# A change to a kernel

A Trainium2 kernel in Tile. Each change is traced through the code before it is run; then its result is given, and at the end why.

## The inputs

From the reference program:

~~~python
kernel_name = 'mk_xattn_ffn_d1_seqx_r2_9b4629'
~~~

The reference program's inputs, by name, type and shape:

~~~text
x: float32 [8, 1024, 512]
ctx_768: float32 [8, 64, 384]
L0_xattn_Wq: float32 [512, 512]
L0_xattn_Wk: float32 [384, 512]
L0_xattn_Wv: float32 [384, 512]
L0_xattn_Wo: float32 [512, 512]
L0_xattn_bo: float32 [512]
L0_ffn_w_gate: float32 [2048, 512]
L0_ffn_w_up: float32 [2048, 512]
L0_ffn_w_down: float32 [512, 2048]
~~~

## The kernel

This version passes the check below. Parts that the changes do not touch are left out, as marked.

~~~python
from contextlib import ExitStack
import concourse.bass as bass
import concourse.tile as tile
from concourse import mybir
from concourse.bass import ts
from concourse.masks import make_identity
from concourse._compat import with_exitstack
F32 = mybir.dt.float32
BF16 = mybir.dt.bfloat16
U16 = mybir.dt.uint16
FP8 = mybir.dt.float8e4
AF = mybir.ActivationFunctionType
ALU = mybir.AluOpType
AX = mybir.AxisListType
PSUM = bass.MemoryType.PSUM
ET = mybir.EngineType
ALL = {ET.PE, ET.Activation, ET.DVE, ET.Pool, ET.SP}
P = 128
HEADS = 8
EPS = 1e-5
CLIP = 1e-5
MAGIC = 12582912.0
# ... lines 23 to 37 left out
):
    nc = tc.nc
    B, S, D = x.shape
    L, C = context.shape[1:]
    FF = w_gate.shape[0]
    ND = D // P
    NC = C // P
    NF = FF // P
    NS = FF // 512
    BL = B * L
    NT = S // P
    NQ = NT // 2
    NU = B * NT
    LEAD = 6
    HALF = FF // 2
    assert D == 512 and L * 2 == P and D == HEADS * 64 and BL == 512
    const = ctx.enter_context(tc.tile_pool(name="const", bufs=1))
    apool = ctx.enter_context(tc.tile_pool(name="apool", bufs=1))
    small = ctx.enter_context(tc.tile_pool(name="small", bufs=4))
    fpool = ctx.enter_context(tc.tile_pool(name="fpool", bufs=2))
    psum = ctx.enter_context(tc.tile_pool(name="psum", bufs=1, space=PSUM))
    ctx.enter_context(tc.manual_schedule(engines=ALL))
    rounds = {"product": [6, 7], "bank": [0, 1, 2, 3, 4, 5], "x": [6], "z": [7], "y": [7]}
    def next_bank(kind, name):
        n = rounds[kind].pop(0)
        rounds[kind].append(n)
        return psum.tile([P, 512], F32, tag=f"bank_{n}", name=name)
    def product(name):
        return next_bank("product", name)
    def bank(name):
        return next_bank("bank", name)
    def transposed(name):
        return bank(name).rearrange("p (n m) -> p n m", n=ND)
    ident = const.tile([P, P], F32, name="ident")
    make_identity(nc, ident)
    magic = const.tile([P, 1], F32, name="magic")
    nc.vector.memset(magic, MAGIC)
    minus_magic = const.tile([P, 1], F32, name="minus_magic")
    nc.vector.memset(minus_magic, -MAGIC)
    neg_half = const.tile([P, 3], F32, name="neg_half")
    nc.gpsimd.memset(neg_half, -0.5)
    wq_t = const.tile([P, ND, D], F32, name="wq_t")
    wo_sb = const.tile([P, ND, D], F32, name="wo_sb")
    bo_sb = const.tile([P, D], F32, name="bo_sb")
    k_t = const.tile([P, ND, BL], F32, name="k_t")
    v_t = const.tile([P, ND, BL], F32, name="v_t")
    wg_t = const.tile([P, NF, ND // 2, P], U16, name="wg_t")
    arena = const.tile([P, 2 * ND * FF], BF16, name="arena")
# ... lines 86 to 92 left out
    )
    def every_other(pairs, e):
        return pairs.bitcast(FP8).rearrange("p (m e) -> p e m", e=2)[:, e]
    def in_chunks(whole):
        return whole.rearrange("q (c p e) -> q c e p", p=P, e=2)
    def as_chunks(row):
        return row.rearrange("q (c e p) -> q c e p", p=P, e=2)
    score_rooms = [const.tile([P, ND, 512], F32, name=f"score_w_{i}") for i in range(3)]
    value_rooms = [const.tile([P, ND, D], F32, name=f"value_w_{i}") for i in range(3)]
    x_room = const.tile([P, 12 * D], F32, name="x_room")
    ones = x_room[:, 10 * D :][:, :P]
    nc.vector.memset(ones, 1.0)
    ln_room = const.tile([P, 4 * D], F32, name="ln_room")
    room = const.tile([P, 6 * D * 2], F32, name="room")
    h_rooms = [room[:, ts(i, 2 * D)] for i in range(3)]
    hq_rooms = [room[:, 6 * D + i * D :][:, :D].bitcast(BF16) for i in range(2)]
# ... lines 109 to 112 left out
    LATE = NU - 10
# ... lines 114 to 116 left out
    w_step = const.tile([P, 3], F32, name="w_step")
    w_scale = const.tile([P, 3], F32, name="w_scale")
    x_in = x.rearrange("b (p q r) d -> b q p r d", p=P, q=NQ)
    x_out = out.rearrange("b (p q r) d -> b q p r d", p=P, q=NQ)
    x_tiles = {}
    def load_x(pair):
        t = x_room[:, ts(pair % 6, 2 * D)].rearrange("p (r d) -> p r d", r=2)
        nc.sync.dma_start(out=t, in_=x_in[pair // NQ, pair % NQ])
        x_tiles[pair] = t
    def x_tile(i):
        return x_tiles[i // 2][:, i % 2, :]
    at = 0
    def early(*shape):
        nonlocal at
        n = 2 * shape[0] * shape[1]
        t = arena[:, at : at + n].bitcast(F32).rearrange("p (n d) -> p n d", n=shape[0])
        at += n
        return t
# ... lines 135 to 139 left out
    def transpose_context(c):
        held["context", c] = pt = transposed(f"ctx_tp_{c}")
        for k in range(NC):
            n, d = (0, k) if c == NC else (1 + k, c)
            nc.tensor.transpose(pt[:, k, :], ctx_sb[:, n, ts(d, P)], ident)
    def copy_context(c, copy):
        frm = held["context", c][:, :NC, :]
        if c == NC:
            copy(ctx_t[:, :, : 2 * L], frm)
        else:
            copy(ctx_t[:, c, 2 * L :], frm.rearrange("p n m -> p (n m)"))
    early_cols, late_cols = slice(0, 2 * L), slice(2 * L, BL)
    def project_context(w_sb, j, cols, name):
        pm = bank(f"{name}_{j}")[:, : cols.stop - cols.start]
        for c in range(NC):
            nc.tensor.matmul(
                pm, lhsT=w_sb[:, c, ts(j, P)], rhs=ctx_t[:, c, cols],
                start=(c == 0), stop=(c == NC - 1),
            )
        held[name, j] = pm
    def copy_projected(to, j, cols, name, copy):
        copy(to[:, j, cols], held[name, j])
    def transpose_wq(j):
        held["wq", j] = pt = transposed(f"wq_tp_{j}")
        for n in range(ND):
            nc.tensor.transpose(pt[:, n, :], wq_sb[:, n, ts(j, P)], ident)
    def centre_wq(j):
        row = held["wq", j].rearrange("p n m -> p (n m)")
        st = small.tile([P, 6], F32, tag="st", name=f"st_wq_{j}")
        nc.vector.bn_stats(st, row)
        mv = small.tile([P, 2], F32, tag="mv", name=f"mv_wq_{j}", bufs=8)
        nc.vector.bn_aggr(mv, st)
        nc.vector.tensor_scalar(wq_t[:, j, :], row, mv[:, 0:1], 0.125, ALU.subtract, ALU.mult)
    score_w, value_w = {}, {}
    held = {}
    def score_products(two, c):
        for b in (2 * two, 2 * two + 1):
            score_w[b] = score_rooms[b % 3]
        pm = [bank(f"score_ps_{two}_{c}_{h}") for h in range(2)]
# ... lines 179 to 185 left out
        held["score", c] = pm
    def score_copies(two, c, h, copy):
        frm = held["score", c][h].rearrange("p (j b l) -> p b j l", j=ND, b=2)
        for b in range(2):
            to = score_w[2 * two + b][:, c, :].rearrange("p (j h l) -> p h j l", j=ND, h=2)
            copy(to[:, h], frm[:, b])
    def value_products(two, j):
        for b in (2 * two, 2 * two + 1):
            value_w[b] = value_rooms[b % 3]
        pm = [bank(f"value_ps_{two}_{j}_{h}") for h in range(2)]
        for h in range(2):
            rows = slice(64 * h, 64 * h + 64)
            nc.tensor.matmul(
                pm[h], lhsT=v_t[rows, j, ts(two, 2 * L)], rhs=wo_sb[rows, j, :],
                start=True, stop=True,
            )
        held["value", j] = pm
    def value_copies(two, j, h, copy):
        for b in range(2):
            to = value_w[2 * two + b][64 * h : 64 * h + 64, j, :]
            frm = held["value", j][h][64 * b : 64 * b + 64, :]
            if j == 0 and h == 0:
                nc.vector.tensor_tensor(to, frm, bo_sb[64 * b : 64 * b + 64, :], ALU.add)
            else:
                copy(to, frm)
    def mean_var(src, name, to=None):
        st = small.tile([P, 6], F32, tag="st", name=f"st_{name}")
        nc.vector.bn_stats(st, src)
        if to is None:
            to = small.tile([P, 2], F32, tag="mv", name=f"mv_{name}", bufs=8)
        nc.vector.bn_aggr(to, st)
        return to
    def inverse_std(var, name):
        n = var.shape[1]
        ve = small.tile([P, n], F32, tag=f"ve_{n}", name=f"ve_{name}")
        nc.gpsimd.tensor_scalar(ve, var, EPS, 1.0, ALU.add, ALU.mult)
        rs = small.tile([P, n], F32, tag=f"rs_{n}", name=f"rs_{name}", bufs=8)
        nc.gpsimd.tensor_tensor(rs, ve, neg_half[:, :n], ALU.pow)
        return rs
    def norm_stats(*tiles):
        tiles = [t for t in tiles if t]
        n = len(tiles)
        mv = small.tile([P, n, 2], F32, tag=f"mv_{n}", name=f"mv_{tiles[0].name}", bufs=8)
        for i, t in enumerate(tiles):
            t.x = x_tile(t.i)
            t.mv = mean_var(t.x, t.name, mv[:, i, :])
        rs = inverse_std(mv[:, :, 1], tiles[0].name)
        for i, t in enumerate(tiles):
            t.rs = rs[:, i : i + 1]
    def act_scale(am, steps, name, dq=None):
        step = small.tile([P, 1], F32, tag="step", name=f"step_{name}")
        nc.vector.tensor_scalar(step, am, CLIP, 1.0 / 127.0, ALU.max, ALU.mult)
        scale = small.tile([P, 1], F32, tag="scale", name=f"scale_{name}")
        nc.vector.reciprocal(scale, step)
        if dq is None:
            dq = small.tile([P, 2], F32, tag="dq", name=f"dq_{name}")
        n = steps.shape[1]
        nc.vector.tensor_scalar(dq[:, :n], steps, step, None, ALU.mult)
        return scale, dq
    def split(src, name, room):
        halves = apool.tile([P, 2, D], U16, tag=f"{room}2", name=f"split_{name}")
        nc.gpsimd.tensor_copy(halves, src.bitcast(U16).rearrange("p (d h) -> p h d", h=2))
        halves_t = apool.tile([P, 2 * ND, P], U16, tag=f"{room}2_t", name=f"split_t_{name}")
        nc.sync.dma_start_transpose(out=halves_t, in_=halves.rearrange("p h d -> p (h d)"))
        return halves_t
    def join(copy, halves_t, name):
        whole = apool.tile(
            [P, ND, P], F32, tag=f"{name[0]}_t", name=f"{name[0]}_t_{name}", bufs=2
        )
        copy(
            whole.rearrange("p c t -> p (c t)").bitcast(U16).rearrange("p (m h) -> p h m", h=2),
            halves_t.rearrange("p (h c) t -> p h (c t)", h=2),
        )
        return whole
    class Attention:
        def __init__(self, i):
            self.i, self.b, self.name = i, i // NT, f"a{i}"
        def transpose_x(self):
            self.x = x_tile(self.i)
            self.pt = transposed(f"x_tp_{self.name}")
            for c in range(ND):
                nc.tensor.transpose(self.pt[:, c, :], self.x[:, ts(c, P)], ident)
        def copy_x(self):
            self.x_t = apool.tile([P, ND, P], F32, tag="x_t", name=f"x_t_{self.name}", bufs=2)
            nc.scalar.copy(self.x_t, self.pt)
        def split_x(self):
            self.x = x_tile(self.i)
            self.x2_t = split(self.x, f"x_{self.name}", "x")
        def join_x(self):
            self.x_t = join(nc.scalar.copy, self.x2_t, f"x_{self.name}")
        def split_p(self, room="p"):
            self.p2_t = split(self.p.rearrange("p h l -> p (h l)"), f"p_{self.name}", room)
        def join_p(self, copy):
            self.p_t = join(copy, self.p2_t, f"p_{self.name}")
        def scores(self, chunks):
            if chunks[0] == 0:
                self.pm = product(f"scores_{self.name}")
            for c in chunks:
                nc.tensor.matmul(
                    self.pm, lhsT=self.x_t[:, c, :], rhs=score_w[self.b][:, c, :],
                    start=(c == 0), stop=(c == ND - 1),
                )
        def new_p(self):
            self.p = apool.tile([P, HEADS, L], F32, tag="p", name=f"p_{self.name}", bufs=2)
        def less_maximum(self, scores=None):
            if scores is None:
                scores = self.pm.rearrange("p (h l) -> p h l", h=HEADS)
                self.new_p()
            pm = scores
            mx = small.tile([P, HEADS], F32, tag="mx", name=f"mx_{self.name}")
            nc.vector.tensor_reduce(mx, pm, AX.X, ALU.max)
            nc.vector.tensor_tensor(
                self.p, pm, mx.unsqueeze(2).to_broadcast([P, HEADS, L]), ALU.subtract
            )
        def exponentials(self):
            nc.scalar.activation(self.p, self.p, AF.Exp, scale=self.rs)
        def sums(self):
            sm = small.tile([P, HEADS], F32, tag="sm", name=f"sm_{self.name}")
            nc.vector.tensor_reduce(sm, self.p, AX.X, ALU.add)
            self.rc = small.tile([P, HEADS], F32, tag="rc", name=f"rc_{self.name}")
            nc.vector.reciprocal(self.rc, sm)
        def probabilities(self):
            rc = self.rc.unsqueeze(2).to_broadcast([P, HEADS, L])
            nc.gpsimd.tensor_tensor(self.p, self.p, rc, ALU.mult)
        def transpose_p(self):
            self.pt = transposed(f"p_tp_{self.name}")
            p = self.p.rearrange("p h l -> p (h l)")
            for j in range(ND):
                nc.tensor.transpose(self.pt[:, j, :], p[:, ts(j, P)], ident)
        def copy_p(self):
            self.p_t = apool.tile([P, ND, P], F32, tag="p_t", name=f"p_t_{self.name}", bufs=2)
            nc.scalar.copy(self.p_t, self.pt)
        def output(self, chunks):
            if chunks[0] == 0:
                self.pm = product(f"attn_{self.name}")
            for j in chunks:
                nc.tensor.matmul(
                    self.pm, lhsT=self.p_t[:, j, :], rhs=value_w[self.b][:, j, :],
                    start=(j == 0), stop=(j == ND - 1),
                )
        def residual(self):
            nc.vector.tensor_tensor(self.x, self.pm, self.x, ALU.add)
    def block(w, i, j):
        return w[:, ts(i, 2), ts(j, 2 * P)]
    def weight_sums(w, sums, which=(1, 3, 2, 4)):
        w11, w12, w21, w22 = (block(w, i, j) for i in range(2) for j in range(2))
        for n in which:
            to, plus, less = {
                1: (sums[0], w12, w11), 2: (sums[1], w22, sums[0]),
                3: (w12, w22, w12), 4: (sums[2], w21, sums[1]),
            }[n]
            nc.gpsimd.tensor_tensor(to, plus, less, ALU.subtract)
    class Seven:
        def __init__(self, name, lefts, w, sums):
            self.name, self.lefts, self.w, self.sums, self.banks = name, lefts, w, sums, {}
        def left(self, t, i):
            return self.lefts[t][:, ts(i, 2), :]
        def add(self):
            p11, p12, p21, p22 = (self.left(t, i) for t in range(2) for i in range(2))
            s1, s2, s3, s4 = block_sums
            nc.gpsimd.tensor_tensor(s1, p21, p22, ALU.add)
            nc.gpsimd.tensor_tensor(s2, s1, p11, ALU.subtract)
            nc.gpsimd.tensor_tensor(s3, p11, p21, ALU.subtract)
            nc.gpsimd.tensor_tensor(s4, p12, s2, ALU.subtract)
        def product(self, which):
            s1, s2, s3, s4 = block_sums
            p, w, first = {
                "x1": (self.left(0, 0), block(self.w, 0, 0), True),
                "x2": (s2, self.sums[1], False),
                "x3": (s3, block(self.w, 0, 1), False),
                "x4": (self.left(1, 1), self.sums[2], False),
                "z1": (s1, self.sums[0], True),
                "z2": (s4, block(self.w, 1, 1), False),
                "y": (self.left(0, 1), block(self.w, 1, 0), True),
            }[which]
            if first:
                self.banks[which[0]] = next_bank(which[0], f"{which[0]}_{self.name}")
            pm = self.banks[which[0]][:, : 2 * P]
            for c in range(2):
                nc.tensor.matmul(
                    pm, lhsT=p[:, c, :], rhs=w[:, c, :], start=first and c == 0,
                    stop=c == 1, skip_group_check=not first,
                )
            return pm
    class Pair:
        def __init__(self, i):
            self.tiles = att[2 * i], att[2 * i + 1]
            self.b, self.name = self.tiles[0].b, f"pair{i}"
        def start_scores(self):
            lefts = [t.x_t for t in self.tiles]
            self.seven = Seven(f"s_{self.name}", lefts, score_w[self.b], score_sums)
        def start_output(self):
            lefts = [t.p_t for t in self.tiles]
            self.seven = Seven(f"o_{self.name}", lefts, value_w[self.b], value_sums)
# ... lines 380 to 382 left out
        }
        def scores(self, which):
            pm = self.seven.product(which)
            if which == "y":
                for t in self.tiles:
                    t.new_p()
            t, n = self.places[which]
            to = self.tiles[t].p.rearrange("p h l -> p (h l)")[:, ts(n, 2 * P)]
            if which in ("y", "x2", "z1", "x4"):
                return lambda: nc.scalar.copy(to, pm)
            return lambda: nc.vector.tensor_tensor(to, to, pm, ALU.add)
        def output(self, which):
            pm = self.seven.product(which)
            t, n = self.places[which]
            to = self.tiles[t].x[:, ts(n, 2 * P)]
            return lambda: nc.vector.tensor_tensor(to, to, pm, ALU.add)
    class FeedForward:
        def __init__(self, i):
            self.i, self.name = i, f"f{i}"
            self.last = i == NU - 1
        def normalise(self):
            self.ln = ln_room[:, ts(self.i % 2, D)]
            nc.vector.tensor_scalar(
                self.ln, self.x, self.mv[:, 0:1], self.rs, ALU.subtract, ALU.mult
            )
        def scale_x(self):
            am = small.tile([P, 1], F32, tag="am", name=f"am_x_{self.name}")
            nc.vector.tensor_reduce(am, self.ln, AX.X, ALU.max, apply_absolute_value=True)
            late = late_dq[:, ts(self.i % 8, 2)] if self.i >= LATE else None
            self.scale, self.dq = act_scale(am, w_step[:, 0:2], f"x_{self.name}", late)
        def quantise_x(self):
            self.round_x()
            self.shrink_x()
            self.turn_x()
        def round_x(self):
            nc.scalar.activation(self.ln, self.ln, AF.Identity, bias=magic, scale=self.scale)
        def shrink_x(self):
            self.xq = fpool.tile([P, D], BF16, tag="xq", name=f"xq_{self.name}", bufs=1)
            nc.gpsimd.tensor_scalar(
                as_chunks(self.xq), in_chunks(self.ln), -MAGIC, 1.0, ALU.add, ALU.mult
            )
        def turn_x(self):
            if self.i >= LATE:
                self.xq_t = late_xq_t[:, ts(self.i % 8, ND), :]
            else:
                self.xq_t = fpool.tile([P, ND, P], BF16, tag="xq_t", name=f"xq_t_{self.name}")
            nc.sync.dma_start_transpose(out=self.xq_t, in_=self.xq)
        def gate_up(self, s):
            if s == 0:
                self.h, self.ps = [], {}
                n = 4 if self.last else 2
                self.am = small.tile([P, n], F32, tag="am_h", name=f"am_h_{self.name}")
            if s % 2 == 0:
                self.h.append(h_rooms[(2 * self.i + s // 2) % 3])
            pg = bank(f"g_{self.name}_{s}")
            pu = bank(f"u_{self.name}_{s}")
            for ps, w_t in ((pg, wg_t), (pu, wu_t)):
                for c in range(ND):
                    rhs = w_t[:, ts(s, 4), c // 2, :].bitcast(FP8)
                    nc.tensor.matmul(
                        ps, lhsT=self.xq_t[:, c, :],
                        rhs=rhs.rearrange("p n (f e) -> p n e f", e=2)[:, :, c % 2],
                        start=(c == 0), stop=(c == ND - 1),
                    )
            self.ps[s] = pg, pu
        def intermediate(self, s):
            self.gated(s)
            self.largest(s)
        def gated(self, s):
            pg, pu = self.ps[s]
            h = self.h[s // 2]
            sg = ln_room[:, 2 * D + s % 2 * D :][:, :D]
            nc.scalar.activation(sg, pg, AF.Silu, scale=self.dq[:, 0:1])
            nc.vector.scalar_tensor_tensor(
                h[:, ts(s % 2, 512)], pu, self.dq[:, 1:2], sg, ALU.mult, ALU.mult
            )
        def largest(self, s):
            h = self.h[s // 2]
            if self.last:
                part = h[:, ts(s % 2, 512)]
                nc.vector.tensor_reduce(
                    self.am[:, s : s + 1], part, AX.X, ALU.max, apply_absolute_value=True
                )
            elif s % 2 == 1:
                nc.vector.tensor_reduce(
                    self.am[:, s // 2 : s // 2 + 1], h, AX.X, ALU.max, apply_absolute_value=True
                )
        def scale_h(self):
            am = small.tile([P, 1], F32, tag="am", name=f"am_{self.name}")
            nc.vector.tensor_reduce(am, self.am, AX.X, ALU.max)
            self.scale, self.dq = act_scale(am, w_step[:, 2:3], f"h_{self.name}")
        def quantise_h(self, i):
            self.hq_t = hq_t_rooms[self.i % 2]
            h, hq = self.h[i], hq_rooms[i]
            nc.scalar.activation(h, h, AF.Identity, bias=magic, scale=self.scale)
            nc.gpsimd.tensor_scalar(as_chunks(hq), in_chunks(h), -MAGIC, 1.0, ALU.add, ALU.mult)
            nc.sync.dma_start_transpose(out=self.hq_t[:, ts(i, NF // 2), :], in_=hq)
        def output(self):
            pm = product(f"down_{self.name}")
            for f in range(NF):
                nc.tensor.matmul(
                    pm, lhsT=self.hq_t[:, f, :], rhs=every_other(wd_t[:, f // 2, :], f % 2),
                    start=(f == 0), stop=(f == NF - 1),
                )
            nc.vector.scalar_tensor_tensor(
                self.x, pm, self.dq[:, 0:1], self.x, ALU.mult, ALU.add
            )
            pair = self.i // 2
            if self.i == NU - 2:
                nc.sync.dma_start(out=x_out[pair // NQ, pair % NQ][:, 0, :], in_=self.x)
            elif self.i % 2 == 1:
                nc.sync.dma_start(out=x_out[pair // NQ, pair % NQ], in_=x_tiles[pair])
        def quantise_h_last(self):
            self.hq_t = last_hq_t
            h = self.h[0]
            for q in range(2):
                nc.scalar.activation(
                    h[:, ts(q, 512)], h[:, ts(q, 512)], AF.Identity, bias=magic, scale=self.scale
                )
            nc.vector.tensor_scalar(self.h[1], self.h[1], self.scale, MAGIC, ALU.mult, ALU.add)
            nc.vector.tensor_scalar(
                as_chunks(hq_rooms[1]), in_chunks(self.h[1]), -MAGIC, 1.0, ALU.add, ALU.mult
            )
            for q in range(2):
                nc.gpsimd.tensor_scalar(
                    as_chunks(hq_rooms[0][:, ts(q, 512)]), in_chunks(h[:, ts(q, 512)]),
                    -MAGIC, 1.0, ALU.add, ALU.mult,
                )
            for i in (1, 0):
                nc.sync.dma_start_transpose(
                    out=self.hq_t[:, ts(i, NF // 2), :], in_=hq_rooms[i]
                )
        def output_last(self):
            pm = [product(f"down_{self.name}_{n}")[:, : D // 2] for n in range(2)]
            halves = list(range(NF // 2, NF)), list(range(NF // 2))
            for part in halves:
                for n in range(2):
                    for f in part:
                        rhs = every_other(wd_t[:, f // 2, ts(n, D // 2)], f % 2)
                        nc.tensor.matmul(
                            pm[n], lhsT=self.hq_t[:, f, :], rhs=rhs,
                            start=(f == halves[0][0]), stop=(f == halves[1][-1]),
                        )
            pair = self.i // 2
            for n in range(2):
                x = self.x[:, ts(n, D // 2)]
                nc.vector.scalar_tensor_tensor(x, pm[n], self.dq[:, 0:1], x, ALU.mult, ALU.add)
                nc.sync.dma_start(
                    out=x_out[pair // NQ, pair % NQ][:, 1, ts(n, D // 2)], in_=x
                )
    weights = [(w_gate, wg_t), (w_up, wu_t), (w_down, wd_t)]
    chunks = {}
# ... lines 535 to 549 left out
        chunks[i, c] = t
    sums = [small.tile([P, 4], F32, tag=f"wsum_{i}", name=f"wsum_{i}", bufs=1) for i in range(3)]
    unused = arena[:, 6 * NC * D :][:, :2048]
    def chunk_sum(n, on_scalar):
        i, c = divmod(n, 4)
        t, to = chunks[i, c], sums[i][:, c : c + 1]
        if on_scalar:
            nc.scalar.activation(unused, t, AF.Abs, accum_out=to)
        else:
            nc.vector.tensor_reduce(to, t, AX.X, ALU.add, apply_absolute_value=True)
    def weight_total(i):
        held["total", i] = small.tile([P, 1], F32, tag="wtot", name=f"wtot_{i}")
        nc.vector.tensor_reduce(held["total", i], sums[i], AX.X, ALU.add)
    def spread_total(i):
        held["mean", i] = pm = bank(f"wtot_ps_{i}")
        nc.tensor.matmul(pm[:, 0:1], lhsT=ones, rhs=held["total", i], start=True, stop=True)
    def weight_scale(i):
        nc.vector.tensor_scalar(
            w_step[:, i : i + 1], held["mean", i][:, 0:1], 1.0 / (FF * D), CLIP, ALU.mult, ALU.max
        )
        nc.vector.reciprocal(w_scale[:, i : i + 1], w_step[:, i : i + 1])
    rounded_by = {}
    def part(n):
        return chunks[n // 8, n % 8 // 2][:, ts(n % 2, 1024)]
    def round_half(n, where):
        scale = w_scale[:, n // 8 : n // 8 + 1]
        rounded_by[n] = where
        if where == "a":
            nc.scalar.activation(part(n), part(n), AF.Identity, bias=magic, scale=scale)
        else:
            engine = nc.vector if where == "v" else nc.gpsimd
            engine.tensor_scalar(part(n), part(n), scale, MAGIC, ALU.mult, ALU.add)
    def shrink_half(n):
        tag = ("x2", "p2", "x2_t", "p2_t")[n % 4]
        held["half", n] = wq = apool.tile([P, 2 * D], BF16, tag=tag, name=f"wq_{n}")
        if rounded_by[n] == "a":
            nc.gpsimd.tensor_scalar(wq, part(n), -MAGIC, 1.0, ALU.add, ALU.mult)
        else:
            held["half", n] = signs = wq[:, :D].bitcast(FP8)
            nc.scalar.activation(signs, part(n), AF.Sign, bias=minus_magic, saturate=False)
    def clip_half(n):
        wq = held["half", n]
        clipped = apool.tile([P, 2 * D], FP8, tag="clipped", name=f"clipped_{n}", bufs=2)
        held["half", n] = clipped
        nc.vector.tensor_scalar(clipped, wq, -1.0, 1.0, ALU.max, ALU.min, saturate=False)
    def turn_half(n):
        i, c, g = n // 8, n % 8 // 2, n % 2
        w_t = weights[i][1]
        if i < 2:
            to = w_t[:, 4 * c + 2 * g :][:, :2].rearrange("p n c f -> p (n c) f")
        else:
            to = w_t[:, ts(g, 4), ts(c, P)]
        nc.sync.dma_start_transpose(out=to, in_=held["half", n].bitcast(U16))
    att = [Attention(i) for i in range(NU)]
    ffn = [FeedForward(i) for i in range(NU)]
    both = list(range(ND // 2)), list(range(ND // 2, ND))
    every = list(range(ND))
    rows = context.rearrange("b l c -> (b l) c").rearrange("(n p) c -> p n c", p=P)
    first_loads = [
        (ctx_sb[:, :1, :], rows[:, :1, :]),
# ... lines 610 to 616 left out
    copies = {"a": nc.scalar.copy, "v": nc.vector.tensor_copy}
    def ffn_stats(part):
        f = ffn[0]
        if part == "a":
            f.x = x_tile(0)
            f.mv = mean_var(f.x, f.name)
        elif part == "b":
            f.rs = inverse_std(f.mv[:, 1:2], f.name)
        elif part == "c":
            f.normalise()
            f.scale_x()
        else:
            {"d": f.round_x, "e": f.shrink_x, "f": f.turn_x}[part]()
    def keep(table, i, value):
        table[i] = value
    means = {}
    kinds = {
        "load": lambda n: nc.sync.dma_start(out=first_loads[n][0], in_=first_loads[n][1]),
        "load_x": load_x,
        "chunk": load_chunk,
        "context": transpose_context,
        "copy_context": lambda c, e: copy_context(c, copies[e]),
        "wq": transpose_wq,
        "centre_wq": centre_wq,
        "k": lambda j: project_context(wk_sb, j, early_cols, "k"),
        "copy_k": lambda j, e: copy_projected(k_t, j, early_cols, "k", copies[e]),
        "v": lambda j: project_context(wv_sb, j, early_cols, "v"),
        "copy_v": lambda j, e: copy_projected(v_t, j, early_cols, "v", copies[e]),
        "k_late": lambda j: project_context(wk_sb, j, late_cols, "k_late"),
        "copy_k_late": lambda j, e: copy_projected(k_t, j, late_cols, "k_late", copies[e]),
        "v_late": lambda j: project_context(wv_sb, j, late_cols, "v_late"),
        "copy_v_late": lambda j, e: copy_projected(v_t, j, late_cols, "v_late", copies[e]),
        "score": lambda c: score_products(0, c),
        "score_copies": lambda c, e: score_copies(0, c, "va".index(e), copies[e]),
        "value": lambda j: value_products(0, j),
        "value_copies": lambda j, e: value_copies(0, j, "va".index(e), copies[e]),
        "mean_var": lambda i: keep(means, i, mean_var(x_tile(i), f"a{i}")),
# ... lines 654 to 663 left out
        "attend": lambda i: att[i].output(every),
        "residual": lambda i: att[i].residual(),
        "sum": lambda n, e: chunk_sum(n, e == "a"),
        "total": weight_total,
        "spread": spread_total,
        "scale": weight_scale,
        "round": round_half,
        "shrink": shrink_half,
        "clip": clip_half,
        "turn": turn_half,
        "ffn": ffn_stats,
    }
    order = """
        load.0 load.1 load.2 load.6 load_x.0 load.3 chunk.0 chunk.1 chunk.2 chunk.3 context.3
        load.4 load.5 copy_context.3.v load_x.1 chunk.4 k.2 k.0 copy_k.2.v k.1 copy_k.0.a k.3
        copy_k.1.v wq.1 copy_k.3.v wq.2 centre_wq.1 wq.3 context.1 context.2 copy_context.1.a
        context.0 centre_wq.2 copy_context.2.a transpose_x.0 copy_context.0.a copy_x.0
        centre_wq.3 wq.0 chunk.5 chunk.6 chunk.7 mean_var.0 load_x.2 v.1 centre_wq.0 v.0
        inverse_std.0 copy_v.1.a v.3 sum.0.a v_late.1 copy_v.3.v mean_var.1 copy_v.0.v
        inverse_std.1 score.3 sum.1.v score.1 score_copies.3.a k_late.0 score_copies.1.a
        score_copies.3.v sum.2.a score_copies.1.v copy_v_late.1.v copy_k_late.0.v score.0
        sum.3.a score.2 score_copies.0.v k_late.3 score_copies.2.v score_copies.2.a total.0
        score_copies.0.a spread.0 v_late.2 copy_k_late.3.a scale.0 round.0.v round.5.a
        round.6.g value.3 mean_var.3 round.4.g shrink.0 round.2.v v_late.3 inverse_std.3
        value_copies.3.a turn.0 value_copies.3.v round.3.a value.0 mean_var.2 sum.4.a scores.0
        value_copies.0.v inverse_std.2 copy_v_late.2.v sum.5.a round.1.v copy_v_late.3.v
        transpose_x.1 maximum.0 sum.6.a v.2 k_late.1 copy_v.2.a sum.7.v exp.0 v_late.0
        copy_x.1 value_copies.0.a scores.1 sums.0 shrink.1 total.1 copy_v_late.0.v
        probabilities.0 mean_var.5 shrink.2 turn.1 copy_k_late.1.v inverse_std.5 round.7.a
        mean_var.4 turn.2 transpose_p.0 transpose_x.2 shrink.3 maximum.1 value.2 copy_p.0
        chunk.8 copy_x.2 inverse_std.4 chunk.9 spread.1 value.1 clip.3 shrink.4 scale.1 turn.3
        scores.2 value_copies.2.a value_copies.1.v round.13.g turn.4 exp.1 shrink.5
        value_copies.2.v value_copies.1.a round.9.g clip.5 shrink.6 transpose_x.3 sums.1
        round.14.g turn.5 attend.0 copy_x.3 maximum.2 probabilities.1 round.12.a turn.6
        round.8.g sum.9.v exp.2 shrink.7 round.15.a scores.3 round.10.g shrink.8 clip.7
        chunk.10 sums.2 round.11.g turn.7 shrink.9 residual.0 probabilities.2 transpose_p.1
        ffn.a shrink.10 chunk.11 transpose_x.4 k_late.2 maximum.3 copy_p.1 copy_x.4 sum.10.v
        exp.3 attend.1 turn.9 shrink.11 turn.8 copy_k_late.2.a sums.3 turn.11 sum.8.v sum.11.a
        probabilities.3 transpose_p.2 turn.10 scores.4 shrink.12 copy_p.2 total.2 residual.1
        shrink.13 clip.12 turn.12 transpose_x.5 maximum.4 shrink.14 spread.2 turn.13 copy_x.5
        scale.2 shrink.15 attend.2 round.21.a round.17.v turn.14 round.16.g clip.15 exp.4
        load_x.3 round.20.g round.22.v turn.15 shrink.16 sums.4 round.18.g transpose_p.3
        turn.16 shrink.17 residual.2 scores.5 ffn.b copy_p.3 round.19.g turn.17 mean_var.6
        shrink.18 probabilities.4 ffn.c turn.18 shrink.19 attend.3 inverse_std.6 round.23.g
        shrink.20 turn.19 maximum.5 ffn.d turn.20 shrink.21 exp.5 transpose_p.4 residual.3
        ffn.e transpose_x.6 copy_p.4 clip.21 ffn.f copy_x.6 sums.5 attend.4 shrink.22 turn.21
        probabilities.5 shrink.23 turn.22 turn.23 residual.4
    """
    for entry in order.split():
        kind, n, *on = entry.split(".")
        kinds[kind](int(n) if n.isdigit() else n, *on)
    load_x(4)
    weight_sums(score_w[1], score_sums)
    weight_sums(value_w[0], value_sums, (1, 2))
    def quantised(k):
        if k < NU - 11:
            return [k + 1]
        late = {11: [10, 9], 10: [8], 9: [7], 8: [6, 5], 6: [4, 3], 5: [2], 4: [1]}
        return [NU - i for i in late.get(NU - k, [])]
    def downs(k):
        late = NU - 7
        if k < late:
            return [k - 1] if k > 0 else []
        return {late: [], NU - 1: [NU - 3, NU - 2], NU: [NU - 1]}.get(k, [k - 2])
    pairs = [Pair(i) for i in range(NU // 2)]
    FIRST = NT // 2
    for k in range(NU + 1):
        f = ffn[k] if k < NU else None
        quant, extra = ([ffn[i] for i in quantised(k)] + [None, None])[:2]
        alone = att[k + LEAD] if k < 2 else None
        even = k % 2 == 0
        after = att[k + LEAD + 2] if k + LEAD + 2 < NU else None
        scored = pairs[(k + LEAD) // 2] if even and FIRST <= (k + LEAD) // 2 < NU // 2 else None
        soft = pairs[(k + LEAD - 1) // 2] if not even and FIRST <= (k + LEAD - 1) // 2 < NU // 2 else None
        joined = pairs[(k + LEAD - 2) // 2] if even and FIRST <= (k + LEAD - 2) // 2 < NU // 2 else None
        done = pairs[(k + 3) // 2] if not even and 3 <= k < NU - 6 else None
        if k == NU - 6:
            done = pairs[-1]
        if k == 0:
            prev = att[LEAD - 1]
            prev.transpose_p()
            prev.copy_p()
            att[LEAD + 1].transpose_x()
            norm_stats(att[LEAD + 1], quant, after)
        elif (k == 1 or even and k != 2 or k > NU - 6) and k != NU - 6 and quant:
            norm_stats(quant, extra, after)
        b, at = divmod(k + LEAD + 2, NT)
        rounding = [0, 1] if k > 0 and f else []
        def round_next(n):
            for i in rounding[:n]:
                ffn[k - 1].quantise_h(i)
            del rounding[:n]
# ... lines 756 to 758 left out
        if after and even and k != 2:
            after.split_x()
        def part(which):
            if scored:
                return scored.scores(which)
            return done.output(which) if done else lambda: None
# ... lines 765 to 838 left out
        if scored:
            t = scored.tiles[0]
            t.less_maximum(t.p)
        if f:
            f.largest(1)
        if extra:
            extra.normalise()
        if not even and 5 + k // 2 < NU // 2:
            load_x(5 + k // 2)
        if f:
            f.gate_up(2)
            f.intermediate(2)
        part("x4")()
        if after and even:
            after.join_x()
        if scored:
            t = scored.tiles[1]
            t.less_maximum(t.p)
        if extra:
            extra.scale_x()
        if f:
            f.gate_up(3)
            f.gated(3)
        if k in (0, 2):
            att[LEAD + k // 2].join_p(nc.gpsimd.tensor_copy)
        if joined and k < NU - 6:
            joined.tiles[1].join_p(nc.gpsimd.tensor_copy)
        if quant and not early:
            quant.quantise_x()
        if soft:
            soft.tiles[0].join_p(nc.scalar.copy)
            soft.tiles[1].split_p("px"[k == NU - 7])
            if k == NU - 7:
                soft.tiles[1].join_p(nc.gpsimd.tensor_copy)
        if even and 2 <= k < NU - 6 or k == NU - 7:
            following = pairs[(k + 5) // 2]
            following.start_output()
            following.seven.add()
        elif not even and k < NU - 8:
            following = pairs[(k + LEAD + 1) // 2]
            following.start_scores()
            following.seven.add()
        if extra:
            extra.quantise_x()
        if k == NU - 7:
            norm_stats(ffn[k + 3], ffn[k + 4])
        ready = list(scored.tiles) if scored else [att[LEAD + 1]] if k == 1 else []
        if ready:
            nc.scalar.preload_act_table(AF.Exp)
            for t in ready:
                t.exponentials()
            nc.scalar.preload_act_table(AF.Silu)
        if f:
            f.largest(3)
        if k == 1:
            alone.sums()
            alone.probabilities()
            alone.split_p()
        if after and even:
            att[after.i + 1].split_x()
        if at == 0 and 0 < k and b < B:
            weight_sums(score_w[b], score_sums)
        if f:
            f.scale_h()
            if f.last:
                f.quantise_h_last()
        if k + LEAD < NU:
            two, at = divmod(k + LEAD, 2 * NT)
            if two + 1 < B // 2:
                if 8 <= at < 12:
                    score_products(two + 1, at - 8)
                    for h in range(2):
                        score_copies(two + 1, at - 8, h, nc.scalar.copy)
                elif 12 <= at:
                    value_products(two + 1, at - 12)
                    for h in range(2):
                        value_copies(two + 1, at - 12, h, nc.scalar.copy)
        for i in downs(k):
            if i == NU - 1:
                ffn[i].output_last()
            else:
                ffn[i].output()
_INS = [
    "x", "ctx_768", "L0_xattn_Wq", "L0_xattn_Wk", "L0_xattn_Wv", "L0_xattn_Wo", "L0_xattn_bo",
    "L0_ffn_w_gate", "L0_ffn_w_up", "L0_ffn_w_down",
]
_OUTS = [((8, 1024, 512), "float32")]
def kernel(**inputs):
    import numpy as _np
# ... lines 928 to 930 left out
    from concourse.bass_utils import run_bass_kernel_spmd as _run
    nc = _bacc.Bacc("TRN2", target_bir_lowering=False, num_devices=1)
    arrays, args = {}, []
    for name in _INS:
        a = _np.ascontiguousarray(inputs[name])
        arrays[f"in_{name}_dram"] = a
        args.append(nc.dram_tensor(f"in_{name}_dram", a.shape, _mybir.dt.from_np(a.dtype), kind="ExternalInput").ap())
    for i, (shape, dtype) in enumerate(_OUTS):
        dt = _mybir.dt.from_np(_np.dtype(dtype))
        args.append(nc.dram_tensor(f"out_{i}_dram", shape, dt, kind="ExternalOutput").ap())
# ... lines 941 to 946 left out
~~~

## The check

Each version is built for the chip and then run in the instruction-level simulator with its race detector on. The run must end, and the outputs must be finite and agree with the reference within bounds. A version can fail by a data race, a semaphore race, a deadlock, NaN or inf, wrong values, a read of memory that it has not written, or a refusal by the build. The simulator fills memory that was never written with NaN and refuses most reads of bytes that still belong to an earlier tile. Tile gives a tile its slot at its first write; tiles of one tag take their slots in the order in which the code first writes them, while other ready work may be reordered; a deadlock over slots is found when the kernel is built.

## Change 1, to the kernel above

~~~diff
--- before.py
+++ after.py
@@ -70,6 +70,8 @@
         return bank(name).rearrange("p (n m) -> p n m", n=ND)
     ident = const.tile([P, P], F32, name="ident")
     make_identity(nc, ident)
+    ident_b = const.tile([P, P], BF16, name="ident_b")
+    nc.vector.tensor_copy(ident_b, ident)
     magic = const.tile([P, 1], F32, name="magic")
     nc.vector.memset(magic, MAGIC)
     minus_magic = const.tile([P, 1], F32, name="minus_magic")
@@ -150,13 +152,18 @@
             copy(ctx_t[:, c, 2 * L :], frm.rearrange("p n m -> p (n m)"))
     early_cols, late_cols = slice(0, 2 * L), slice(2 * L, BL)
     def project_context(w_sb, j, cols, name):
-        pm = bank(f"{name}_{j}")[:, : cols.stop - cols.start]
+        new = product if (name, j) in (("k_late", 0), ("k_late", 3)) else bank
+        pm = new(f"{name}_{j}")[:, : cols.stop - cols.start]
         for c in range(NC):
             nc.tensor.matmul(
                 pm, lhsT=w_sb[:, c, ts(j, P)], rhs=ctx_t[:, c, cols],
                 start=(c == 0), stop=(c == NC - 1),
             )
         held[name, j] = pm
+    def keep_busy(n):
+        pm = product("busy")
+        for _ in range(n):
+            nc.tensor.matmul(pm[:, :P], lhsT=ones, rhs=ones, start=True, stop=True)
     def copy_projected(to, j, cols, name, copy):
         copy(to[:, j, cols], held[name, j])
     def transpose_wq(j):
@@ -242,21 +249,17 @@
         n = steps.shape[1]
         nc.vector.tensor_scalar(dq[:, :n], steps, step, None, ALU.mult)
         return scale, dq
-    def split(src, name, room):
-        halves = apool.tile([P, 2, D], U16, tag=f"{room}2", name=f"split_{name}")
-        nc.gpsimd.tensor_copy(halves, src.bitcast(U16).rearrange("p (d h) -> p h d", h=2))
-        halves_t = apool.tile([P, 2 * ND, P], U16, tag=f"{room}2_t", name=f"split_t_{name}")
-        nc.sync.dma_start_transpose(out=halves_t, in_=halves.rearrange("p h d -> p (h d)"))
-        return halves_t
-    def join(copy, halves_t, name):
-        whole = apool.tile(
-            [P, ND, P], F32, tag=f"{name[0]}_t", name=f"{name[0]}_t_{name}", bufs=2
-        )
-        copy(
-            whole.rearrange("p c t -> p (c t)").bitcast(U16).rearrange("p (m h) -> p h m", h=2),
-            halves_t.rearrange("p (h c) t -> p h (c t)", h=2),
-        )
-        return whole
+    def turn_chunks(to, chunks, name, copy):
+        n = len(chunks)
+        pt = bank(f"turn_tp_{name}").bitcast(BF16)[:, : n * P].rearrange("p (n m) -> p n m", n=n)
+        for c, chunk in enumerate(chunks):
+            nc.tensor.transpose(pt[:, c, :], chunk, ident_b)
+        copy(to, pt)
+    later = []
+    def turn_now():
+        for turn in later:
+            turn()
+        later.clear()
     class Attention:
         def __init__(self, i):
             self.i, self.b, self.name = i, i // NT, f"a{i}"
@@ -269,14 +272,15 @@
             self.x_t = apool.tile([P, ND, P], F32, tag="x_t", name=f"x_t_{self.name}", bufs=2)
             nc.scalar.copy(self.x_t, self.pt)
         def split_x(self):
-            self.x = x_tile(self.i)
-            self.x2_t = split(self.x, f"x_{self.name}", "x")
+            pass
         def join_x(self):
-            self.x_t = join(nc.scalar.copy, self.x2_t, f"x_{self.name}")
-        def split_p(self, room="p"):
-            self.p2_t = split(self.p.rearrange("p h l -> p (h l)"), f"p_{self.name}", room)
-        def join_p(self, copy):
-            self.p_t = join(copy, self.p2_t, f"p_{self.name}")
+            self.transpose_x()
+            self.copy_x()
+        def split_p(self, room=None):
+            pass
+        def join_p(self, copy=None):
+            self.transpose_p()
+            self.copy_p()
         def scores(self, chunks):
             if chunks[0] == 0:
                 self.pm = product(f"scores_{self.name}")
@@ -426,7 +430,9 @@
                 self.xq_t = late_xq_t[:, ts(self.i % 8, ND), :]
             else:
                 self.xq_t = fpool.tile([P, ND, P], BF16, tag="xq_t", name=f"xq_t_{self.name}")
-            nc.sync.dma_start_transpose(out=self.xq_t, in_=self.xq)
+            chunks = [self.xq[:, ts(c, P)] for c in range(ND)]
+            to = self.xq_t
+            later.append(lambda: turn_chunks(to, chunks, f"xq_{self.name}", nc.scalar.copy))
         def gate_up(self, s):
             if s == 0:
                 self.h, self.ps = [], {}
@@ -476,7 +482,9 @@
             h, hq = self.h[i], hq_rooms[i]
             nc.scalar.activation(h, h, AF.Identity, bias=magic, scale=self.scale)
             nc.gpsimd.tensor_scalar(as_chunks(hq), in_chunks(h), -MAGIC, 1.0, ALU.add, ALU.mult)
-            nc.sync.dma_start_transpose(out=self.hq_t[:, ts(i, NF // 2), :], in_=hq)
+            chunks = [hq[:, ts(f, P)] for f in range(NF // 2)]
+            to, copy = self.hq_t[:, ts(i, NF // 2), :], (nc.scalar.copy, nc.vector.tensor_copy)[i]
+            later.append(lambda: turn_chunks(to, chunks, f"hq_{self.name}_{i}", copy))
         def output(self):
             pm = product(f"down_{self.name}")
             for f in range(NF):
@@ -509,8 +517,10 @@
                     -MAGIC, 1.0, ALU.add, ALU.mult,
                 )
             for i in (1, 0):
-                nc.sync.dma_start_transpose(
-                    out=self.hq_t[:, ts(i, NF // 2), :], in_=hq_rooms[i]
+                turn_chunks(
+                    self.hq_t[:, ts(i, NF // 2), :],
+                    [hq_rooms[i][:, ts(f, P)] for f in range(NF // 2)], f"hq_{self.name}_{i}",
+                    (nc.scalar.copy, nc.vector.tensor_copy)[i],
                 )
         def output_last(self):
             pm = [product(f"down_{self.name}_{n}")[:, : D // 2] for n in range(2)]
@@ -585,21 +595,37 @@
         if rounded_by[n] == "a":
             nc.gpsimd.tensor_scalar(wq, part(n), -MAGIC, 1.0, ALU.add, ALU.mult)
         else:
-            held["half", n] = signs = wq[:, :D].bitcast(FP8)
-            nc.scalar.activation(signs, part(n), AF.Sign, bias=minus_magic, saturate=False)
+            nc.scalar.activation(wq, part(n), AF.Sign, bias=minus_magic)
     def clip_half(n):
-        wq = held["half", n]
-        clipped = apool.tile([P, 2 * D], FP8, tag="clipped", name=f"clipped_{n}", bufs=2)
-        held["half", n] = clipped
-        nc.vector.tensor_scalar(clipped, wq, -1.0, 1.0, ALU.max, ALU.min, saturate=False)
+        pass
     def turn_half(n):
         i, c, g = n // 8, n % 8 // 2, n % 2
         w_t = weights[i][1]
+        wq = held["half", n]
+        pt = bank(f"w_tp_{n}").bitcast(BF16)
         if i < 2:
-            to = w_t[:, 4 * c + 2 * g :][:, :2].rearrange("p n c f -> p (n c) f")
+            src = wq.rearrange("q (r k p e) -> q r k e p", r=2, k=ND // 2, e=2)
+            pt = pt.rearrange("p (r k e f) -> p r k e f", r=2, k=ND // 2, e=2)
+            for r in range(2):
+                for k in range(ND // 2):
+                    for e in range(2):
+                        nc.tensor.transpose(pt[:, r, k, e, :], src[:, r, k, e, :], ident_b)
+            to = w_t[:, 4 * c + 2 * g :][:, :2].rearrange("p n c f -> p (n c f)")
+            to = to.bitcast(FP8).rearrange("p (x f e) -> p x f e", x=2 * (ND // 2), e=2)
+            pt = pt.rearrange("p r k e f -> p (r k) e f")
         else:
-            to = w_t[:, ts(g, 4), ts(c, P)]
-        nc.sync.dma_start_transpose(out=to, in_=held["half", n].bitcast(U16))
+            src = wq.rearrange("q (k p e) -> q k e p", k=4, e=2)
+            pt = pt.rearrange("p (k e d) -> p k e d", k=4, e=2)
+            for k in range(4):
+                for e in range(2):
+                    nc.tensor.transpose(pt[:, k, e, :], src[:, k, e, :], ident_b)
+            to = w_t.rearrange("p f d -> p (f d)").bitcast(FP8)
+            to = to.rearrange("p (f d e) -> p f d e", f=NF // 2, e=2)
+            to = to[:, ts(g, 4), ts(c, P), :]
+        for e in range(2):
+            nc.vector.tensor_scalar(
+                to[:, :, :, e], pt[:, :, e, :], -1.0, 1.0, ALU.max, ALU.min, saturate=False
+            )
     att = [Attention(i) for i in range(NU)]
     ffn = [FeedForward(i) for i in range(NU)]
     both = list(range(ND // 2)), list(range(ND // 2, ND))
@@ -633,6 +659,7 @@
     kinds = {
         "load": lambda n: nc.sync.dma_start(out=first_loads[n][0], in_=first_loads[n][1]),
         "load_x": load_x,
+        "busy": keep_busy,
         "chunk": load_chunk,
         "context": transpose_context,
         "copy_context": lambda c, e: copy_context(c, copies[e]),
@@ -674,14 +701,14 @@
         "ffn": ffn_stats,
     }
     order = """
-        load.0 load.1 load.2 load.6 load_x.0 load.3 chunk.0 chunk.1 chunk.2 chunk.3 context.3
-        load.4 load.5 copy_context.3.v load_x.1 chunk.4 k.2 k.0 copy_k.2.v k.1 copy_k.0.a k.3
+        load.0 load.1 load.2 load.6 load_x.0 load.3 chunk.0 chunk.1 chunk.2 chunk.3 busy.7 context.3
+        load.4 load.5 copy_context.3.v load_x.1 chunk.4 busy.8 k.2 k.0 copy_k.2.v k.1 copy_k.0.a k.3
         copy_k.1.v wq.1 copy_k.3.v wq.2 centre_wq.1 wq.3 context.1 context.2 copy_context.1.a
         context.0 centre_wq.2 copy_context.2.a transpose_x.0 copy_context.0.a copy_x.0
-        centre_wq.3 wq.0 chunk.5 chunk.6 chunk.7 mean_var.0 load_x.2 v.1 centre_wq.0 v.0
+        k_late.0 centre_wq.3 wq.0 chunk.5 chunk.6 chunk.7 mean_var.0 load_x.2 v.1 centre_wq.0 v.0 copy_k_late.0.v
         inverse_std.0 copy_v.1.a v.3 sum.0.a v_late.1 copy_v.3.v mean_var.1 copy_v.0.v
-        inverse_std.1 score.3 sum.1.v score.1 score_copies.3.a k_late.0 score_copies.1.a
-        score_copies.3.v sum.2.a score_copies.1.v copy_v_late.1.v copy_k_late.0.v score.0
+        inverse_std.1 score.3 copy_v_late.1.v sum.1.v score.1 score_copies.3.a score_copies.1.a
+        score_copies.3.v sum.2.a score_copies.1.v score.0
         sum.3.a score.2 score_copies.0.v k_late.3 score_copies.2.v score_copies.2.a total.0
         score_copies.0.a spread.0 v_late.2 copy_k_late.3.a scale.0 round.0.v round.5.a
         round.6.g value.3 mean_var.3 round.4.g shrink.0 round.2.v v_late.3 inverse_std.3
@@ -703,10 +730,10 @@
         shrink.13 clip.12 turn.12 transpose_x.5 maximum.4 shrink.14 spread.2 turn.13 copy_x.5
         scale.2 shrink.15 attend.2 round.21.a round.17.v turn.14 round.16.g clip.15 exp.4
         load_x.3 round.20.g round.22.v turn.15 shrink.16 sums.4 round.18.g transpose_p.3
-        turn.16 shrink.17 residual.2 scores.5 ffn.b copy_p.3 round.19.g turn.17 mean_var.6
-        shrink.18 probabilities.4 ffn.c turn.18 shrink.19 attend.3 inverse_std.6 round.23.g
-        shrink.20 turn.19 maximum.5 ffn.d turn.20 shrink.21 exp.5 transpose_p.4 residual.3
-        ffn.e transpose_x.6 copy_p.4 clip.21 ffn.f copy_x.6 sums.5 attend.4 shrink.22 turn.21
+        turn.16 shrink.17 residual.2 scores.5 ffn.b copy_p.3 round.19.g turn.17
+        shrink.18 probabilities.4 ffn.c turn.18 shrink.19 attend.3 round.23.g
+        shrink.20 turn.19 maximum.5 mean_var.6 inverse_std.6 ffn.d turn.20 shrink.21 transpose_p.4 copy_p.4 exp.5
+        residual.3 ffn.e transpose_x.6 clip.21 ffn.f copy_x.6 sums.5 attend.4 shrink.22 turn.21
         probabilities.5 shrink.23 turn.22 turn.23 residual.4
     """
     for entry in order.split():
@@ -913,6 +940,7 @@
                     value_products(two + 1, at - 12)
                     for h in range(2):
                         value_copies(two + 1, at - 12, h, nc.scalar.copy)
+        turn_now()
         for i in downs(k):
             if i == NU - 1:
                 ffn[i].output_last()
~~~

### Trace

1. The hunks in order.
- `ident_b`: new BF16 const tile, copied on the vector engine.
- `project_context`: `k_late` 0 and 3 move from the six-bank round to banks 6 and 7. `keep_busy` writes a product bank from `ones`.
- `split`/`join` go. `turn_chunks` takes one `bank`, runs BF16 transposes and one copy. `later` and `turn_now` are new.
- `split_x`/`split_p` become empty. `join_*` become PE transposes with a scalar copy.
- `turn_x`, `quantise_h`: the transposing DMA becomes a closure in `later`. `quantise_h_last` calls `turn_chunks` directly.
- `shrink_half`, `clip_half`, `turn_half`: Sign writes BF16, clip is empty, and the turn takes one `bank`, eight transposes and two vector clips.
- `kinds` gains `busy`, `order` is edited, and `turn_now()` is called before `downs(k)`.

2. `ident_b` is written by `nc.vector.tensor_copy(ident_b, ident)` after `make_identity`, before any transpose that reads it. BF16 in, BF16 PSUM view out. The Trainium skill's PSUM page says a transpose writes its input dtype uncast and, for 2-byte elements, in aligned pairs; each chunk here is 128 contiguous outputs from an even start, so elements land at their own addresses. This closes.

3. `keep_busy` reads `ones = x_room[:, 10 * D :][:, :P]`, memset during setup. Could a load overwrite it first? Room 5 belongs to pair 5, and the `order` loads only pairs 0 to 3. Seven and eight matmuls each use `start=True` on one 128-column region that is never read. Harmless.

4. `turn_half` layout. For i < 2 the target is 2*2*128 U16 = 512 U16 = 1024 FP8, viewed as x=4, f=128, e=2. The PSUM side is (r k)=4, e=2, f=128. Shapes match for `to[:, :, :, e]` against `pt[:, :, e, :]`, [128, 4, 128] each. For i = 2, `ts(g, 4)` and `ts(c, P)` give [128, 4, 128, 2], also matching. Size: 1024 BF16 = 2048 bytes, exactly one bank. This closes.

5. Slots of `wq`: four tags, n % 4. `shrink.4` follows `turn.0`, `shrink.8` follows `turn.4`, `shrink.11` follows `turn.7`, `shrink.12` follows `turn.8`. Every previous reader is written before its successor. This closes.

6. Bank rotation in the `order`. All engines are under `manual_schedule(engines=ALL)`, so each engine takes its own instructions in written order. `rounds["bank"]` holds six banks with one slot each. Before the change the turns used no bank; now each takes one. Question: does any turn take a bank whose previous reader is written later on the engine that must read the turn?

First stretch: `v_late.2`, `value.3` (2), `v_late.3`, `turn.0`, `value.0` (2). The seventh, `value.0` half 1, reuses `v_late.2`'s bank. Its reader `copy_v_late.2.v` is on the vector engine behind `value_copies.0.v`, which needs only half 0, whose matmul precedes half 1. The vector engine reaches the copy and half 1 proceeds. No cycle.

7. Middle stretch, quoted: `value.2 copy_p.0 chunk.8 copy_x.2 inverse_std.4 chunk.9 spread.1 value.1 clip.3 shrink.4 scale.1 turn.3 scores.2 value_copies.2.a value_copies.1.v round.13.g turn.4 exp.1 shrink.5 value_copies.2.v`. Call the next free position X.
- `value.2`: `pm = [bank(...) for h in range(2)]` takes X (half 0) and X+1 (half 1).
- `spread.1` takes X+2.
- `value.1` takes X+3 and X+4.
- `turn.3` takes X+5.
- `scores.2` uses `product` in the printed `Attention.scores`. Its entry in `kinds` lies in the left-out lines and is taken as that call.
- `turn.4` takes X+6 = X, the bank of `value.2` half 0.

8. Who reads `value.2` half 0? `value_copies(0, j, "va".index(e), copies[e])` with e = "v" gives h = 0 on the vector engine, so the reader is `value_copies.2.v`. `value_copies.2.a` reads only half 1 on the scalar engine. In the vector queue the order is: `value_copies.1.v`, the two clips of `turn.4`, then later `value_copies.2.v`.

9. The chain closes on itself. The transposes of `turn.4` are the first writes of the new tile in X and need the old tile released, which needs `value_copies.2.v`. That instruction sits behind the `tensor_scalar` clips of `turn.4` in the same strict-order queue. The clips need the transposes. No other instruction can break this: tiles of one tag are first written in code order, and X has one slot. Before the change `turn.4` was a DMA from SBUF, so the late `value_copies.2.v` held nothing up. This is a deadlock on every schedule.

10. `later` and `turn_now`. The only call of `turn_now` is at the end of an iteration of the k loop. In the `order`, `ffn.f` calls `f.turn_x` for `ffn[0]`, which now only appends a closure. At k = 0, `f.gate_up(2)` and its fellows read `lhsT=self.xq_t[:, c, :]` of `ffn[0]`, an `fpool` tile since 0 < LATE. Is there an earlier writer? None: `turn_now` is a new name, so no unchanged left-out line can call it. The tile is read before its first write. If that read waited for the slot, the PE would block ahead of the very transposes that fill the tile, a second hang; if not, the read takes unwritten bytes.

11. For later k below NU - 11, `quantised(k) = [k + 1]` is turned at the end of k, before `gate_up` at k+1; from NU - 11 on, the tiles that `quantised(k)` lists are also turned before their own `gate_up`. `quantise_h` of k-1 is turned before `downs(k)`. The closures bind `to`, `chunks` and `copy` per call, so nothing is rebound. At k = 53, 56 and 58 two `xq` tiles share one slot: the second `shrink_x` waits for the first's transposes, and little on the pool engine follows that the PE needs. No cycle shows there in the printed lines.

12. Ranking. The cycle of steps 7 to 9 comes in the prologue, holds on every schedule, and is a slot cycle that the build finds before anything is simulated. The unwritten `xq_t` of step 10 comes later in the program and may itself appear as a hang or as an unwritten read. The forecast is a deadlock, with a read of unwritten memory as the second choice.

Verdict before the run: it deadlocks (chance of passing: 3 in 100).

### Result

The version deadlocked.

~~~text
DeadlockException: Deadlock detected!
Tile w_tp_4_551 (needed by I-552, InstMatmult from kernel.py::612) is waiting for a slot of tag 'bank_5' of pool 'psum' (bufs=1); all of that tag's slots are held by value_ps_0_2_0_506.
If the tiles on a line above must be live at the same time, raise bufs= for their tag or give some of them another tag.
  line 969, in kernel: with _tile.TileContext(nc) as tc:
~~~

## Trying a fix

Steps 7 to 9 found it: w_tp_4_551 waits for bank_5, held by value_ps_0_2_0_506 until value_copies.2.v, so that copy moves before turn.4. Deferral also leaves step 10's xq_t unwritten, ffn[62]'s hq_rooms overwritten by quantise_h_last, and odd tiles' p held past the next pair's new_p.

~~~diff
--- before.py
+++ after.py
@@ -720,6 +720,6 @@
         mean_var.4 turn.2 transpose_p.0 transpose_x.2 shrink.3 maximum.1 value.2 copy_p.0
         chunk.8 copy_x.2 inverse_std.4 chunk.9 spread.1 value.1 clip.3 shrink.4 scale.1 turn.3
-        scores.2 value_copies.2.a value_copies.1.v round.13.g turn.4 exp.1 shrink.5
-        value_copies.2.v value_copies.1.a round.9.g clip.5 shrink.6 transpose_x.3 sums.1
+        scores.2 value_copies.2.a value_copies.1.v value_copies.2.v round.13.g turn.4 exp.1 shrink.5
+        value_copies.1.a round.9.g clip.5 shrink.6 transpose_x.3 sums.1
         round.14.g turn.5 attend.0 copy_x.3 maximum.2 probabilities.1 round.12.a turn.6
         round.8.g sum.9.v exp.2 shrink.7 round.15.a scores.3 round.10.g shrink.8 clip.7
@@ -740,4 +740,5 @@
         kind, n, *on = entry.split(".")
         kinds[kind](int(n) if n.isdigit() else n, *on)
+    turn_now()
     load_x(4)
     weight_sums(score_w[1], score_sums)
@@ -887,15 +888,11 @@
             f.gate_up(3)
             f.gated(3)
-        if k in (0, 2):
-            att[LEAD + k // 2].join_p(nc.gpsimd.tensor_copy)
-        if joined and k < NU - 6:
-            joined.tiles[1].join_p(nc.gpsimd.tensor_copy)
+        if k == 0:
+            att[LEAD].join_p()
         if quant and not early:
             quant.quantise_x()
         if soft:
             soft.tiles[0].join_p(nc.scalar.copy)
-            soft.tiles[1].split_p("px"[k == NU - 7])
-            if k == NU - 7:
-                soft.tiles[1].join_p(nc.gpsimd.tensor_copy)
+            soft.tiles[1].join_p()
         if even and 2 <= k < NU - 6 or k == NU - 7:
             following = pairs[(k + 5) // 2]
@@ -921,5 +918,5 @@
             alone.sums()
             alone.probabilities()
-            alone.split_p()
+            alone.join_p()
         if after and even:
             att[after.i + 1].split_x()
@@ -929,4 +926,5 @@
             f.scale_h()
             if f.last:
+                turn_now()
                 f.quantise_h_last()
         if k + LEAD < NU:
~~~

With value_copies.2.v moved, each later bank claim in the order follows its previous reader. One flush writes ffn[0].xq_t before k = 0, and another reads ffn[62]'s hq_rooms before their overwrite. Odd tiles now join where split_p stood, so both p slots are free for the next pair, with no added buffer. The left-out loop lines are the main risk: they may hold a bank or p_t reader that makes another cycle. A pass is likelier than not. Chance of passing: 72 in 100.

The patched version passed the check.

The run confirms that the patched version builds and agrees with the reference; it was not run on a chip. It cures the slot cycle and keeps the PE transposes. It gives up the room between `split_p` and the join of odd tiles, and the clips of `turn.4` now queue behind two more copies. "Deferral" misnames the source of the held `p`: that is the emptied `split_p`. That part rests on left-out loop lines, and no run tested it alone.

## Why change 1 failed

Each tag `bank_n` has one slot, and a new tile may be written in it once the readers of the old one have run. On engines that take their instructions in written order, such a reader must not stand behind anything that waits for the new tile. The rule comes from the code and the build's message. Before the change the turn was a transposing DMA that used no bank, so the late copy blocked nothing.

The second rule concerns closures in `later`: they are issued when `turn_now()` is called, so the call must precede both the first reader of what they write and the next write to the same tile or room that they read. A new tile in the same slot is another case: its first write waits for the old tile's readers, and is safe as long as that wait closes no cycle. The transposing DMAs stood at the printed call and met this by themselves. That rule comes from the code; the one passing run does not isolate it.

On a chip. The build stops while the instructions are being ordered, so no program exists and nothing reaches a chip.

The trace in hindsight. Step 9 decided it, on the rotation counted in step 7 and the reader found in step 8. Step 7 took the `scores` entry of `kinds`, which is left out, to be the printed call on `product`; the pair that the build named agrees with that count. Step 10's fault was never run, because the build stopped first; the patched version calls `turn_now()` after the `order` loop. Step 11 passes over k = 63, where `quantise_h_last` would rewrite `hq_rooms` ahead of the pending transposes for `ffn[62]`; the added flush there has no run of its own either. The remark in step 11 about two `xq` tiles sharing a slot at k = 53, 56 and 58 is borne out as far as a deadlock goes: the patched version leaves those lines alone, and it builds. The trace did not ask how long `p` is held once `split_p` is empty, and whether that alone would have stopped the build is unsettled.

To carry over. When a DMA transpose becomes a PE transpose that draws from a shared one-slot bank rotation, recount the rotation and check that the last reader of each reused bank stands, on its engine, before any instruction that waits for the new tile. When the transpose is also deferred, check that it is issued before its result is read and before its source is rewritten.
